# A change to a kernel

A Trainium2 kernel in Tile for eight cores. Each change is traced through the code before it is run; then its result is given, and at the end why.

## The inputs

From the reference program:

~~~python
kernel_name = 'mk_prb_d1_jaxref_r4_b561d4'
_drawn_inputs = setup_float32
def setup_float32(seed: int=0):
    np.random.seed(seed)
    _w = jnp.asarray
    def _L0_attn_setup():
        import jax, jax.numpy as jnp
        import numpy as np
        D_MODEL = 512
        NUM_HEADS = 16
        DK = D_MODEL // NUM_HEADS
        key = jax.random.key(0)
        kx, kq, kk, kv, ko = jax.random.split(key, 5)
        s = 1.0 / np.sqrt(D_MODEL)
        return {'x': jax.random.normal(kx, (4, 512, D_MODEL), dtype=jnp.float32), 'Wq': jax.random.normal(kq, (D_MODEL, D_MODEL), dtype=jnp.float32) * s, 'Wk': jax.random.normal(kk, (D_MODEL, D_MODEL), dtype=jnp.float32) * s, 'Wv': jax.random.normal(kv, (D_MODEL, D_MODEL), dtype=jnp.float32) * s, 'Wo': jax.random.normal(ko, (D_MODEL, D_MODEL), dtype=jnp.float32) * s}
    _L0_attn_in = _L0_attn_setup()
    def _L0_ffn_setup():
        import jax, jax.numpy as jnp
        import numpy as np
        B, S, H, I = (1, 64, 512, 1536)
        def _quantized_matmul(x, w, scale):
            wq = w.astype(jnp.float8_e4m3fn).astype(x.dtype)
            y = jnp.einsum('bsi,io->bso', x, wq)
            return y * scale
        key = jax.random.key(0)
        ks = jax.random.split(key, 7)
        return {'x': jax.random.normal(ks[0], (B, S, H), dtype=jnp.float32), 'gate_w': jax.random.normal(ks[1], (H, I), dtype=jnp.float32) * 0.02, 'up_w': jax.random.normal(ks[2], (H, I), dtype=jnp.float32) * 0.02, 'down_w': jax.random.normal(ks[3], (I, H), dtype=jnp.float32) * 0.02, 'gate_scale': jax.random.uniform(ks[4], (I,), dtype=jnp.float32, minval=0.5, maxval=1.5), 'up_scale': jax.random.uniform(ks[5], (I,), dtype=jnp.float32, minval=0.5, maxval=1.5), 'down_scale': jax.random.uniform(ks[6], (H,), dtype=jnp.float32, minval=0.5, maxval=1.5)}
    _L0_ffn_in = _L0_ffn_setup()
    _d = {'L0_attn_x': _L0_attn_in['x'], 'L0_attn_Wq': _L0_attn_in['Wq'], 'L0_attn_Wk': _L0_attn_in['Wk'], 'L0_attn_Wv': _L0_attn_in['Wv'], 'L0_attn_Wo': _L0_attn_in['Wo'], 'L0_ffn_gate_w': _L0_ffn_in['gate_w'], 'L0_ffn_up_w': _L0_ffn_in['up_w'], 'L0_ffn_down_w': _L0_ffn_in['down_w'], 'L0_ffn_gate_scale': _L0_ffn_in['gate_scale'], 'L0_ffn_up_scale': _L0_ffn_in['up_scale'], 'L0_ffn_down_scale': _L0_ffn_in['down_scale']}
    _x0 = _d['L0_attn_x']
    _d['L0_attn_x'] = jax.random.normal(jax.random.fold_in(jax.random.key(0), 1), (4, 1024, 512), dtype=_x0.dtype)
    del _x0
    return _d
def setup_float32(seed=0):
    import zlib
    import numpy as np
    out = dict(_drawn_inputs(seed))
    spreads = {}
    factors = {}
    for name, (base, spread) in spreads.items():
        noise = np.random.default_rng([zlib.crc32(name.encode()), seed]).standard_normal(out[name].shape)
        drawn = base * np.exp(spread * noise) if base else spread * noise
        out[name] = jnp.asarray(drawn.astype(out[name].dtype))
    for name, factor in factors.items():
        out[name] = (out[name] * factor).astype(out[name].dtype)
    return out
def setup_inputs():
    return {k: jnp.asarray(v).astype(jnp.bfloat16) for k, v in setup_float32(0).items()}
~~~

## The kernel

This version passes the check below.

~~~python
from concourse import mybir
import concourse.bass as bass
from concourse.masks import make_identity
BF = mybir.dt.bfloat16
F32 = mybir.dt.float32
I16 = mybir.dt.int16
ALU = mybir.AluOpType
ACT = mybir.ActivationFunctionType
GROUPS = [list(range(8))]
def input_shard_spec():
    return {
        "L0_attn_x": (("core_a", "core_b"), None, None),
        "L0_attn_Wq": ("hbm", None),
        "L0_attn_Wk": ("hbm", None),
        "L0_attn_Wv": ("hbm", None),
        "L0_ffn_gate_w": (("core_a", "core_b"), "hbm"),
        "L0_ffn_up_w": (("core_a", "core_b"), "hbm"),
        "L0_ffn_down_w": (("core_a", "core_b"), "hbm"),
        "L0_ffn_gate_scale": ("hbm",),
        "L0_ffn_up_scale": ("hbm",),
        "L0_ffn_down_scale": ("hbm",),
    }
ROUNDS = {
    0: [[(0, 0, 0, 512)], [(1, 128, 0, 384), (3, 384, 384, 128)], [(2, 256, 0, 256)]],
    1: [[(0, 0, 0, 512)], [(1, 0, 0, 512)], [(2, 0, 0, 512)], [(3, 0, 0, 512)], [(4, 0, 0, 512)],
        [(5, 128, 0, 384), (7, 384, 384, 128)], [(6, 256, 0, 256)]],
}
def kernel(tc, ins, outs):
    nc = tc.nc
    x = ins["L0_attn_x"]
    out = outs[0]
    pid = nc.partition_id()
    h = pid % 2
    peer = (pid + 1 - 2 * h).with_bounds(min_val=0, max_val=7)
    import contextlib
    with contextlib.ExitStack() as st:
        sb = st.enter_context(tc.tile_pool(name="sb", bufs=1))
        work = st.enter_context(tc.tile_pool(name="work", bufs=3))
        ppool = st.enter_context(tc.tile_pool(name="pp", bufs=7))
        ps = st.enter_context(tc.tile_pool(name="ps", bufs=3, space=bass.MemoryType.PSUM))
        pss = st.enter_context(tc.tile_pool(name="pss", bufs=1, space=bass.MemoryType.PSUM))
        psa = st.enter_context(tc.tile_pool(name="psa", bufs=1, space=bass.MemoryType.PSUM))
        early_st = contextlib.ExitStack()
        early = early_st.enter_context(tc.tile_pool(name="early", bufs=1))
        x_sb = sb.tile([128, 8, 512], BF, name="x_sb")
        for i in range(4):
            nc.sync.dma_start(out=x_sb[:, 2 * i:2 * i + 2, :],
                              in_=x[0, 256 * i:256 * i + 256, :].rearrange("(t p) d -> p t d", p=128))
        wnat = {}
        for n in ("Wq", "Wk", "Wv"):
            wnat[n] = early.tile([128, 2, 512], BF, name=n + "n")
            nc.scalar.dma_start(out=wnat[n][:], in_=ins["L0_attn_" + n][:, :].rearrange("(t p) d -> p t d", p=128))
        gl = early.tile([128, 768], BF, name="gl")
        ul = early.tile([128, 768], BF, name="ul")
        dl = early.tile([128, 3, 256], BF, name="dl")
        nc.gpsimd.dma_start(out=gl[:], in_=ins["L0_ffn_gate_w"][:, :])
        nc.gpsimd.dma_start(out=ul[:], in_=ins["L0_ffn_up_w"][:, :])
        nc.gpsimd.dma_start(out=dl[:], in_=ins["L0_ffn_down_w"][:, :].rearrange("(a p) d -> p a d", p=128))
        gsb = early.tile([128, 768], BF, name="gsb")
        usb = early.tile([128, 768], BF, name="usb")
        dsb = early.tile([128, 256], BF, name="dsb")
        nc.sync.dma_start(out=gsb[:], in_=ins["L0_ffn_gate_scale"][:].partition_broadcast(128))
        nc.sync.dma_start(out=usb[:], in_=ins["L0_ffn_up_scale"][:].partition_broadcast(128))
        nc.sync.dma_start(out=dsb[:], in_=ins["L0_ffn_down_scale"][:].partition_broadcast(128))
        won = early.tile([128, 4, 2, 256], BF, name="won")
        wo_v = ins["L0_attn_Wo"][:, :].rearrange("(t p) d -> p t d", p=128)
        nc.sync.dma_start(out=won[:, :, 0, :], in_=wo_v[:, :, bass.ds(h * 256, 256)])
        nc.sync.dma_start(out=won[:, :, 1, :], in_=wo_v[:, :, bass.ds((1 - h) * 256, 256)])
        ident = sb.tile([128, 128], BF, name="ident")
        make_identity(nc, ident[:])
        mhalf = sb.tile([128, 1], F32, name="mhalf")
        nc.gpsimd.memset(mhalf[:], -0.5)
        gq = sb.tile([128, 768], BF, name="gq")
        uq = sb.tile([128, 768], BF, name="uq")
        dq = sb.tile([128, 3, 256], BF, name="dq")
        gw = sb.tile([128, 8, 768], BF, name="gw")
        uw = sb.tile([128, 8, 768], BF, name="uw")
        dw = sb.tile([128, 8, 768], BF, name="dw")
        snd = [sb.tile([128, 256], BF, name=f"snd{j}") for j in range(4)]
        rcv = [sb.tile([128, 8, 256], BF, name=f"rcv{j}") for j in range(4)]
        osb = [sb.tile([128, 512], BF, name=f"osb{j}") for j in range(4)]
        og = [sb.tile([128, 8, 512], BF, name=f"og{j}") for j in range(4)]
        shared = [t[:] for t in (gw, uw, dw, *rcv, *og)]
        cc = st.enter_context(tc.collective(replica_groups=GROUPS, shared_outs=shared, sems=11))
        def bcast(dst, src, k):
            inc = cc.remote_dma_broadcast_einops(dst, src, remote_sem=cc.sems[k], repeat="R p f -> S p R f")
            cc.wait_inc(cc.sems[k], 16, acquire=[dst])
        ei = [0]
        def evac(dst, src):
            ei[0] += 1
            if ei[0] % 2:
                nc.vector.tensor_copy(dst, src)
            else:
                nc.scalar.copy(dst, src)
        wT = {}
        def transpose_w(n):
            wT[n] = sb.tile([128, 4, 256], BF, name=n + "T")
            for o in range(2):
                p = ps.tile([128, 4, 128], BF, name="tp", tag="ps")
                for k in range(4):
                    nc.tensor.transpose(p[:, k, :], wnat[n][:, o, 128 * k:128 * k + 128], ident[:])
                evac(wT[n][:, :, 128 * o:128 * o + 128], p[:])
        xnT = sb.tile([128, 4, 1024], BF, name="xnT")
        xown = sb.tile([128, 4, 4, 128], BF, name="xown")
        def ln(t):
            s6 = work.tile([128, 6], F32, name="s6")
            nc.vector.bn_stats(s6[:], x_sb[:, t, :])
            mv = work.tile([128, 2], F32, name="mv")
            nc.vector.bn_aggr(mv[:], s6[:])
            ve = work.tile([128, 1], F32, name="ve")
            nc.vector.tensor_scalar(ve[:], mv[:, 1:2], 1e-5, None, op0=ALU.add)
            rs = work.tile([128, 1], F32, name="rs")
            nc.gpsimd.tensor_tensor(rs[:], ve[:], mhalf[:], op=ALU.pow)
            xn = work.tile([128, 512], BF, name="xn")
            nc.vector.tensor_scalar(xn[:], x_sb[:, t, :], mv[:, 0:1], rs[:], op0=ALU.subtract, op1=ALU.mult)
            p = ps.tile([128, 4, 128], BF, name="tp", tag="ps")
            for k in range(4):
                nc.tensor.transpose(p[:, k, :], xn[:, 128 * k:128 * k + 128], ident[:])
            evac(xnT[:, :, 128 * t:128 * t + 128], p[:])
        QT = [sb.tile([128, 1024], BF, name=f"QT{g}") for g in range(2)]
        KT = [sb.tile([128, 1024], BF, name=f"KT{g}") for g in range(2)]
        V = sb.tile([128, 8, 8, 33], BF, name="V")
        nc.gpsimd.memset(V[:, :, :, 32:33], 1.0)
        def qk(n, dst, g, c):
            p = ps.tile([128, 512], F32, name="mm", tag="ps")
            for k in range(4):
                nc.tensor.matmul(p[:], lhsT=wT[n][:, k, 128 * g:128 * g + 128], rhs=xnT[:, k, 512 * c:512 * c + 512],
                                 start=(k == 0), stop=(k == 3))
            evac(dst[g][:, 512 * c:512 * c + 512], p[:])
        def vproj(t):
            p = ps.tile([128, 256], F32, name="mmv", tag="ps")
            for k in range(4):
                nc.tensor.matmul(p[:], lhsT=xnT[:, k, 128 * t:128 * t + 128], rhs=wT["Wv"][:, k, :],
                                 start=(k == 0), stop=(k == 3))
            evac(V[:, t, :, 0:32], p[:].rearrange("p (h d) -> p h d", h=8))
        MAGIC = float(1.5 * 2.0 ** 20)
        def quant(dst, src, scale, nm):
            e = early.tile([128, 768], I16, name="qe")
            nc.vector.tensor_scalar(e[:], src.bitcast(I16), 0x7F80, None, op0=ALU.bitwise_and)
            e2 = early.tile([128, 768], BF, name="qe2")
            nc.vector.tensor_scalar(e2[:], e[:].bitcast(BF), 2.0 ** -6, MAGIC, op0=ALU.max, op1=ALU.mult)
            t = early.tile([128, 768], F32, name="qt")
            nc.vector.tensor_tensor(t[:], src, e2[:], op=ALU.add)
            r = early.tile([128, 768], BF, name="qr")
            nc.vector.tensor_tensor(r[:], t[:], e2[:], op=ALU.subtract)
            rv = r[:].rearrange("p (a c) -> p a c", a=3) if nm == "d" else r[:]
            nc.vector.tensor_tensor(dst, rv, scale, op=ALU.mult)
        Pt = {}
        def scores(g, c):
            for ri, rnd in enumerate(ROUNDS[c]):
                s = pss.tile([128, 4, 512], F32, name="sc")
                for (kt, qo, po, w) in rnd:
                    for hh in range(4):
                        r = slice(32 * hh, 32 * hh + 32)
                        nc.tensor.matmul(s[:, hh, po:po + w], lhsT=KT[g][r, 128 * kt:128 * kt + 128],
                                         rhs=QT[g][r, 512 * c + qo:512 * c + qo + w], start=True, stop=True)
                wt = sum(z[3] for z in rnd)
                pt = ppool.tile([128, 4, 512], BF, name="pt")
                nc.scalar.activation(out=pt[:, :, 0:wt], in_=s[:, :, 0:wt], func=ACT.Exp, scale=float(32 ** -0.5))
                for (kt, qo, po, w) in rnd:
                    if kt >= 4 * c:
                        nc.gpsimd.affine_select(out=pt[:, :, po:po + 128], in_=pt[:, :, po:po + 128],
                                                pattern=[[0, 4], [1, 128]], compare_op=ALU.is_ge, fill=0.0,
                                                base=0, channel_multiplier=-1)
                    Pt[g, c, kt] = (pt, po - qo)
        an = {}
        def av(g, t):
            c = t // 4
            p = psa.tile([128, 4, 33], F32, name="av")
            for hh in range(4):
                for kt in range(t + 1):
                    pt, d = Pt[g, c, kt]
                    q0 = 128 * (t - 4 * c) + d
                    nc.tensor.matmul(p[:, hh, :], lhsT=pt[:, hh, q0:q0 + 128], rhs=V[:, kt, 4 * g + hh, :],
                                     start=(kt == 0), stop=(kt == t))
            rc = work.tile([128, 4, 1], F32, name="rc")
            nc.vector.reciprocal(rc[:], p[:, :, 32:33])
            a = work.tile([128, 4, 32], BF, name="an", bufs=12)
            an[g, t] = a
            nc.vector.tensor_tensor(a[:], p[:, :, 0:32], rc[:].to_broadcast([128, 4, 32]), op=ALU.mult)
        keep = {}
        ratt = {}
        def exchange(j):
            p = ps.tile([128, 2, 2, 128], BF, name="tpa", tag="ps")
            for b in range(2):
                for g in range(2):
                    nc.tensor.transpose(p[:, b, g, :], an[g, 2 * j + b][:].rearrange("p h d -> p (h d)"), ident[:])
            pv = p[:].rearrange("p b g q -> p b (g q)")
            keep[j] = late.tile([128, 256], BF, name=f"keep{j}")
            nc.vector.tensor_copy(snd[j][:].unsqueeze(1), pv[:, bass.ds(1 - h, 1), :])
            nc.vector.tensor_copy(keep[j][:].unsqueeze(1), pv[:, bass.ds(h, 1), :])
            bcast(rcv[j][:], snd[j][:], 3 + j)
            ratt[j] = late.tile([128, 256], BF, name=f"ratt{j}")
            nc.vector.tensor_copy(ratt[j][:].unsqueeze(1), rcv[j][:, bass.ds(peer, 1), :])
        hT = []
        gwv = gw[:].rearrange("p (k s) c -> p k s c", k=4)
        uwv = uw[:].rearrange("p (k s) c -> p k s c", k=4)
        dwv = dw[:].rearrange("p (r s) (a c) -> p r a s c", r=4, a=3)
        xo = xown[:].rearrange("p k j t -> p k (j t)")
        def ffn_h(m):
            hf, cc0 = m // 6, (m % 6) * 128
            pg = ps.tile([128, 512], F32, name="mmg", tag="ps")
            for k in range(4):
                nc.tensor.matmul(pg[:], lhsT=gwv[:, k, hf, cc0:cc0 + 128], rhs=xo[:, k, :], start=(k == 0), stop=(k == 3))
            pu = ps.tile([128, 512], F32, name="mmu", tag="ps")
            for k in range(4):
                nc.tensor.matmul(pu[:], lhsT=uwv[:, k, hf, cc0:cc0 + 128], rhs=xo[:, k, :], start=(k == 0), stop=(k == 3))
            th = work.tile([128, 512], F32, name="th", bufs=2)
            nc.scalar.activation(out=th[:], in_=pg[:], func=ACT.Tanh, scale=0.5)
            sg = work.tile([128, 512], F32, name="sg", bufs=2)
            nc.vector.scalar_tensor_tensor(sg[:], th[:], 1.0, pg[:], op0=ALU.add, op1=ALU.mult)
            nc.vector.scalar_tensor_tensor(hT[m][:], sg[:], 0.5, pu[:], op0=ALU.mult, op1=ALU.mult)
        def final(j):
            p = ps.tile([128, 512], F32, name="mmo", tag="ps")
            for m in range(12):
                nc.tensor.matmul(p[:].rearrange("p (s c) -> p s c", s=2), lhsT=hT[m][:, 128 * j:128 * j + 128],
                                 rhs=dwv[:, m // 3, m % 3, :, :], start=(m == 0), stop=False)
            for k in range(4):
                src = keep[j] if k < 2 else ratt[j]
                nc.tensor.matmul(p[:], lhsT=src[:, 128 * (k % 2):128 * (k % 2) + 128], rhs=WoT[:, k, :],
                                 start=False, stop=(k == 3))
            nc.vector.tensor_tensor(osb[j][:].unsqueeze(1), p[:].unsqueeze(1), x_sb[:, bass.ds(2 * j + h, 1), :], op=ALU.add)
            bcast(og[j][:], osb[j][:], 7 + j)
            ov = out[:, 256 * j:256 * j + 256, :].rearrange("b (s p) d -> p b s d", p=128)
            for q in range(2):
                nc.sync.dma_start(out=ov[:, :, q, :], in_=og[j][:].rearrange("p (b s) d -> p b s d", s=2)[:, :, q, :])
        transpose_w("Wq")
        transpose_w("Wk")
        for t in range(4):
            ln(t)
        for g in range(2):
            qk("Wq", QT, g, 0)
            qk("Wk", KT, g, 0)
        transpose_w("Wv")
        scores(0, 0)
        quant(gq[:], gl[:], gsb[:], "g")
        bcast(gw[:], gq[:], 0)
        quant(uq[:], ul[:], usb[:], "u")
        bcast(uw[:], uq[:], 1)
        for t in range(4):
            vproj(t)
        for t in range(4, 8):
            ln(t)
        scores(1, 0)
        for t in range(4):
            av(0, t)
        dlf = dl[:].rearrange("p a c -> p (a c)")
        quant(dq[:], dlf, dsb[:].unsqueeze(1).to_broadcast([128, 3, 256]), "d")
        bcast(dw[:], dq[:].rearrange("p a c -> p (a c)"), 2)
        for k in range(4):
            nc.vector.tensor_copy(xown[:, k].unsqueeze(2),
                                  xnT[:, k, :].rearrange("p (j s t) -> p j s t", j=4, s=2)[:, :, bass.ds(h, 1), :])
        WoT = sb.tile([128, 4, 512], BF, name="WoT")
        for o in range(4):
            p = ps.tile([128, 4, 128], BF, name="tp", tag="ps")
            wn = won[:, o].rearrange("p s c -> p (s c)")
            for k in range(4):
                nc.tensor.transpose(p[:, k, :], wn[:, 128 * k:128 * k + 128], ident[:])
            evac(WoT[:, :, 128 * o:128 * o + 128], p[:])
        early_st.close()
        late = st.enter_context(tc.tile_pool(name="late", bufs=1, reuse_waits="tile"))
        hT.extend(late.tile([128, 512], BF, name=f"hT{m}") for m in range(12))
        for g in range(2):
            qk("Wq", QT, g, 1)
            qk("Wk", KT, g, 1)
        for t in range(4, 8):
            vproj(t)
        for t in range(4):
            av(1, t)
        exchange(0)
        exchange(1)
        scores(0, 1)
        for m in range(0, 6):
            ffn_h(m)
        for t in range(4, 8):
            av(0, t)
        scores(1, 1)
        for m in range(6, 12):
            ffn_h(m)
        for t in range(4, 8):
            av(1, t)
        exchange(2)
        exchange(3)
        final(0)
        final(1)
        final(2)
        final(3)
~~~

## The check

Each version is built for the chip and then run in the instruction-level simulator with its race detector on. The run must end, and the outputs must be finite and agree with the reference within bounds. A version can fail by a data race, a semaphore race, a deadlock, NaN or inf, wrong values, a read of memory that it has not written, or a refusal by the build. The simulator fills memory that was never written with NaN and refuses most reads of bytes that still belong to an earlier tile. Tile gives a tile its slot at its first write; tiles of one tag take their slots in the order in which the code first writes them, while other ready work may be reordered; a deadlock over slots is found when the kernel is built.

## Change 1, to the kernel above

~~~diff
--- before.py
+++ after.py
@@ -1,6 +1,8 @@
+import contextlib
 from concourse import mybir
 import concourse.bass as bass
 from concourse.masks import make_identity
+from concourse.libnrt import PhysicalAddress, get_dma_mask_from_physical, logical_to_physical_core_id
 BF = mybir.dt.bfloat16
 F32 = mybir.dt.float32
 I16 = mybir.dt.int16
@@ -25,51 +27,70 @@
     1: [[(0, 0, 0, 512)], [(1, 0, 0, 512)], [(2, 0, 0, 512)], [(3, 0, 0, 512)], [(4, 0, 0, 512)],
         [(5, 128, 0, 384), (7, 384, 384, 128)], [(6, 256, 0, 256)]],
 }
+def phys_of(arm, r):
+    return logical_to_physical_core_id(arm.logical - arm.logical % 8 + r, arm.node_id_4, trn_type="TRN2")
+def route(arm, src, dst):
+    return get_dma_mask_from_physical(phys_of(arm, src), phys_of(arm, dst))
+def ones_in(mask):
+    return bin(mask).count("1")
 def kernel(tc, ins, outs):
+    with tc.manual_schedule(engines=None):
+        kernel_body(tc, ins, outs)
+def kernel_body(tc, ins, outs):
     nc = tc.nc
     x = ins["L0_attn_x"]
     out = outs[0]
-    pid = nc.partition_id()
-    h = pid % 2
-    peer = (pid + 1 - 2 * h).with_bounds(min_val=0, max_val=7)
-    import contextlib
     with contextlib.ExitStack() as st:
         sb = st.enter_context(tc.tile_pool(name="sb", bufs=1))
         work = st.enter_context(tc.tile_pool(name="work", bufs=3))
-        ppool = st.enter_context(tc.tile_pool(name="pp", bufs=7))
+        ppool = st.enter_context(tc.tile_pool(name="pp", bufs=10))
         ps = st.enter_context(tc.tile_pool(name="ps", bufs=3, space=bass.MemoryType.PSUM))
         pss = st.enter_context(tc.tile_pool(name="pss", bufs=1, space=bass.MemoryType.PSUM))
         psa = st.enter_context(tc.tile_pool(name="psa", bufs=1, space=bass.MemoryType.PSUM))
         early_st = contextlib.ExitStack()
         early = early_st.enter_context(tc.tile_pool(name="early", bufs=1))
         x_sb = sb.tile([128, 8, 512], BF, name="x_sb")
-        for i in range(4):
-            nc.sync.dma_start(out=x_sb[:, 2 * i:2 * i + 2, :],
-                              in_=x[0, 256 * i:256 * i + 256, :].rearrange("(t p) d -> p t d", p=128))
-        wnat = {}
-        for n in ("Wq", "Wk", "Wv"):
-            wnat[n] = early.tile([128, 2, 512], BF, name=n + "n")
-            nc.scalar.dma_start(out=wnat[n][:], in_=ins["L0_attn_" + n][:, :].rearrange("(t p) d -> p t d", p=128))
+        wnat = {n: early.tile([128, 2, 512], BF, name=n + "n") for n in ("Wq", "Wk", "Wv")}
+        def loadx(eng, t, n):
+            eng.dma_start(out=x_sb[:, t:t + n, :],
+                          in_=x[0, 128 * t:128 * (t + n), :].rearrange("(t p) d -> p t d", p=128))
+        def loadw(eng, n):
+            eng.dma_start(out=wnat[n][:], in_=ins["L0_attn_" + n][:, :].rearrange("(t p) d -> p t d", p=128))
+        loadx(nc.sync, 0, 1)
+        loadw(nc.scalar, "Wq")
+        loadx(nc.sync, 1, 1)
+        loadw(nc.scalar, "Wk")
+        loadx(nc.sync, 2, 1)
+        loadx(nc.sync, 3, 1)
         gl = early.tile([128, 768], BF, name="gl")
         ul = early.tile([128, 768], BF, name="ul")
         dl = early.tile([128, 3, 256], BF, name="dl")
-        nc.gpsimd.dma_start(out=gl[:], in_=ins["L0_ffn_gate_w"][:, :])
-        nc.gpsimd.dma_start(out=ul[:], in_=ins["L0_ffn_up_w"][:, :])
-        nc.gpsimd.dma_start(out=dl[:], in_=ins["L0_ffn_down_w"][:, :].rearrange("(a p) d -> p a d", p=128))
         gsb = early.tile([128, 768], BF, name="gsb")
         usb = early.tile([128, 768], BF, name="usb")
         dsb = early.tile([128, 256], BF, name="dsb")
-        nc.sync.dma_start(out=gsb[:], in_=ins["L0_ffn_gate_scale"][:].partition_broadcast(128))
-        nc.sync.dma_start(out=usb[:], in_=ins["L0_ffn_up_scale"][:].partition_broadcast(128))
-        nc.sync.dma_start(out=dsb[:], in_=ins["L0_ffn_down_scale"][:].partition_broadcast(128))
         won = early.tile([128, 4, 2, 256], BF, name="won")
         wo_v = ins["L0_attn_Wo"][:, :].rearrange("(t p) d -> p t d", p=128)
-        nc.sync.dma_start(out=won[:, :, 0, :], in_=wo_v[:, :, bass.ds(h * 256, 256)])
-        nc.sync.dma_start(out=won[:, :, 1, :], in_=wo_v[:, :, bass.ds((1 - h) * 256, 256)])
+        nc.sync.dma_start(out=gl[:], in_=ins["L0_ffn_gate_w"][:, :])
+        nc.sync.dma_start(out=gsb[:], in_=ins["L0_ffn_gate_scale"][:].partition_broadcast(128))
+        loadx(nc.sync, 4, 2)
+        loadw(nc.sync, "Wv")
+        nc.sync.dma_start(out=ul[:], in_=ins["L0_ffn_up_w"][:, :])
+        nc.sync.dma_start(out=usb[:], in_=ins["L0_ffn_up_scale"][:].partition_broadcast(128))
+        loadx(nc.sync, 6, 2)
+        nc.sync.dma_start(out=dl[:], in_=ins["L0_ffn_down_w"][:, :].rearrange("(a p) d -> p a d", p=128))
+        nc.sync.dma_start(out=dsb[:], in_=ins["L0_ffn_down_scale"][:].partition_broadcast(128))
         ident = sb.tile([128, 128], BF, name="ident")
         make_identity(nc, ident[:])
         mhalf = sb.tile([128, 1], F32, name="mhalf")
         nc.gpsimd.memset(mhalf[:], -0.5)
+        warm = sb.tile([128, 1], F32, name="warm")
+        nc.scalar.activation(out=warm[:], in_=mhalf[:], func=ACT.Exp)
+        V = sb.tile([128, 8, 8, 33], BF, name="V")
+        nc.gpsimd.memset(V[:, :, :, 32:33], 1.0)
+        pid = nc.partition_id()
+        h = pid % 2
+        nc.sync.dma_start(out=won[:, :, 0, :], in_=wo_v[:, :, bass.ds(h * 256, 256)])
+        nc.sync.dma_start(out=won[:, :, 1, :], in_=wo_v[:, :, bass.ds((1 - h) * 256, 256)])
         gq = sb.tile([128, 768], BF, name="gq")
         uq = sb.tile([128, 768], BF, name="uq")
         dq = sb.tile([128, 3, 256], BF, name="dq")
@@ -77,62 +98,66 @@
         uw = sb.tile([128, 8, 768], BF, name="uw")
         dw = sb.tile([128, 8, 768], BF, name="dw")
         snd = [sb.tile([128, 256], BF, name=f"snd{j}") for j in range(4)]
-        rcv = [sb.tile([128, 8, 256], BF, name=f"rcv{j}") for j in range(4)]
+        rcv = [sb.tile([128, 256], BF, name=f"rcv{j}") for j in range(4)]
         osb = [sb.tile([128, 512], BF, name=f"osb{j}") for j in range(4)]
         og = [sb.tile([128, 8, 512], BF, name=f"og{j}") for j in range(4)]
         shared = [t[:] for t in (gw, uw, dw, *rcv, *og)]
         cc = st.enter_context(tc.collective(replica_groups=GROUPS, shared_outs=shared, sems=11))
         def bcast(dst, src, k):
-            inc = cc.remote_dma_broadcast_einops(dst, src, remote_sem=cc.sems[k], repeat="R p f -> S p R f")
+            cc.remote_dma_broadcast_einops(dst, src, remote_sem=cc.sems[k], repeat="R p f -> S p R f")
             cc.wait_inc(cc.sems[k], 16, acquire=[dst])
-        ei = [0]
-        def evac(dst, src):
-            ei[0] += 1
-            if ei[0] % 2:
+        def send(arm, dst_ap, src_ap, k, dst):
+            me = arm.logical % 8
+            pa = PhysicalAddress.from_phys(phys_of(arm, dst))
+            cc.remote_dma(dst_ap, src_ap, remote_sem=cc.sems[k], pid=pa.pnc, routing_id=pa.rid,
+                          dma_engine_mask=route(arm, me, dst))
+        def evac(dst, src, eng):
+            if eng == "v":
                 nc.vector.tensor_copy(dst, src)
             else:
                 nc.scalar.copy(dst, src)
-        wT = {}
-        def transpose_w(n):
-            wT[n] = sb.tile([128, 4, 256], BF, name=n + "T")
-            for o in range(2):
-                p = ps.tile([128, 4, 128], BF, name="tp", tag="ps")
-                for k in range(4):
-                    nc.tensor.transpose(p[:, k, :], wnat[n][:, o, 128 * k:128 * k + 128], ident[:])
-                evac(wT[n][:, :, 128 * o:128 * o + 128], p[:])
+        wT = {n: sb.tile([128, 4, 256], BF, name=n + "T") for n in wnat}
+        WoT = sb.tile([128, 4, 512], BF, name="WoT")
+        def transpose4(dst, src, eng):
+            p = ps.tile([128, 4, 128], BF, name="tp", tag="ps")
+            for k in range(4):
+                nc.tensor.transpose(p[:, k, :], src[:, 128 * k:128 * k + 128], ident[:])
+            evac(dst, p[:], eng)
+        def transpose_w(n, o, eng):
+            transpose4(wT[n][:, :, 128 * o:128 * o + 128], wnat[n][:, o, :], eng)
+        def transpose_wo(o, eng):
+            transpose4(WoT[:, :, 128 * o:128 * o + 128], won[:, o].rearrange("p s c -> p (s c)"), eng)
         xnT = sb.tile([128, 4, 1024], BF, name="xnT")
         xown = sb.tile([128, 4, 4, 128], BF, name="xown")
-        def ln(t):
+        mvs, rss, xns = {}, {}, {}
+        def ln_stats(t):
             s6 = work.tile([128, 6], F32, name="s6")
             nc.vector.bn_stats(s6[:], x_sb[:, t, :])
-            mv = work.tile([128, 2], F32, name="mv")
+            mv = mvs[t] = work.tile([128, 2], F32, name="mv", bufs=4)
             nc.vector.bn_aggr(mv[:], s6[:])
             ve = work.tile([128, 1], F32, name="ve")
             nc.vector.tensor_scalar(ve[:], mv[:, 1:2], 1e-5, None, op0=ALU.add)
-            rs = work.tile([128, 1], F32, name="rs")
+            rs = rss[t] = work.tile([128, 1], F32, name="rs", bufs=4)
             nc.gpsimd.tensor_tensor(rs[:], ve[:], mhalf[:], op=ALU.pow)
-            xn = work.tile([128, 512], BF, name="xn")
-            nc.vector.tensor_scalar(xn[:], x_sb[:, t, :], mv[:, 0:1], rs[:], op0=ALU.subtract, op1=ALU.mult)
-            p = ps.tile([128, 4, 128], BF, name="tp", tag="ps")
-            for k in range(4):
-                nc.tensor.transpose(p[:, k, :], xn[:, 128 * k:128 * k + 128], ident[:])
-            evac(xnT[:, :, 128 * t:128 * t + 128], p[:])
+        def ln_norm(t):
+            xns[t] = work.tile([128, 512], BF, name="xn", bufs=4)
+            nc.vector.tensor_scalar(xns[t][:], x_sb[:, t, :], mvs[t][:, 0:1], rss[t][:], op0=ALU.subtract, op1=ALU.mult)
+        def ln_t(t, eng):
+            transpose4(xnT[:, :, 128 * t:128 * t + 128], xns[t][:], eng)
         QT = [sb.tile([128, 1024], BF, name=f"QT{g}") for g in range(2)]
         KT = [sb.tile([128, 1024], BF, name=f"KT{g}") for g in range(2)]
-        V = sb.tile([128, 8, 8, 33], BF, name="V")
-        nc.gpsimd.memset(V[:, :, :, 32:33], 1.0)
-        def qk(n, dst, g, c):
+        def qk(n, dst, g, lo, w, eng):
             p = ps.tile([128, 512], F32, name="mm", tag="ps")
             for k in range(4):
-                nc.tensor.matmul(p[:], lhsT=wT[n][:, k, 128 * g:128 * g + 128], rhs=xnT[:, k, 512 * c:512 * c + 512],
+                nc.tensor.matmul(p[:, 0:w], lhsT=wT[n][:, k, 128 * g:128 * g + 128], rhs=xnT[:, k, lo:lo + w],
                                  start=(k == 0), stop=(k == 3))
-            evac(dst[g][:, 512 * c:512 * c + 512], p[:])
-        def vproj(t):
+            evac(dst[g][:, lo:lo + w], p[:, 0:w], eng)
+        def vproj(t, eng):
             p = ps.tile([128, 256], F32, name="mmv", tag="ps")
             for k in range(4):
                 nc.tensor.matmul(p[:], lhsT=xnT[:, k, 128 * t:128 * t + 128], rhs=wT["Wv"][:, k, :],
                                  start=(k == 0), stop=(k == 3))
-            evac(V[:, t, :, 0:32], p[:].rearrange("p (h d) -> p h d", h=8))
+            evac(V[:, t, :, 0:32], p[:].rearrange("p (h d) -> p h d", h=8), eng)
         MAGIC = float(1.5 * 2.0 ** 20)
         def quant(dst, src, scale, nm):
             e = early.tile([128, 768], I16, name="qe")
@@ -146,24 +171,25 @@
             rv = r[:].rearrange("p (a c) -> p a c", a=3) if nm == "d" else r[:]
             nc.vector.tensor_tensor(dst, rv, scale, op=ALU.mult)
         Pt = {}
-        def scores(g, c):
-            for ri, rnd in enumerate(ROUNDS[c]):
-                s = pss.tile([128, 4, 512], F32, name="sc")
-                for (kt, qo, po, w) in rnd:
-                    for hh in range(4):
-                        r = slice(32 * hh, 32 * hh + 32)
-                        nc.tensor.matmul(s[:, hh, po:po + w], lhsT=KT[g][r, 128 * kt:128 * kt + 128],
-                                         rhs=QT[g][r, 512 * c + qo:512 * c + qo + w], start=True, stop=True)
-                wt = sum(z[3] for z in rnd)
-                pt = ppool.tile([128, 4, 512], BF, name="pt")
-                nc.scalar.activation(out=pt[:, :, 0:wt], in_=s[:, :, 0:wt], func=ACT.Exp, scale=float(32 ** -0.5))
-                for (kt, qo, po, w) in rnd:
-                    if kt >= 4 * c:
-                        nc.gpsimd.affine_select(out=pt[:, :, po:po + 128], in_=pt[:, :, po:po + 128],
-                                                pattern=[[0, 4], [1, 128]], compare_op=ALU.is_ge, fill=0.0,
-                                                base=0, channel_multiplier=-1)
-                    Pt[g, c, kt] = (pt, po - qo)
-        an = {}
+        def score_round(g, c, ri):
+            rnd = ROUNDS[c][ri]
+            s = pss.tile([128, 4, 512], F32, name="sc")
+            for (kt, qo, po, w) in rnd:
+                for hh in range(4):
+                    r = slice(32 * hh, 32 * hh + 32)
+                    nc.tensor.matmul(s[:, hh, po:po + w], lhsT=KT[g][r, 128 * kt:128 * kt + 128],
+                                     rhs=QT[g][r, 512 * c + qo:512 * c + qo + w], start=True, stop=True)
+            wt = sum(z[3] for z in rnd)
+            pt = ppool.tile([128, 4, 512], BF, name="pt")
+            nc.scalar.activation(out=pt[:, :, 0:wt], in_=s[:, :, 0:wt], func=ACT.Exp, scale=float(32 ** -0.5))
+            for (kt, qo, po, w) in rnd:
+                if kt >= 4 * c:
+                    nc.gpsimd.affine_select(out=pt[:, :, po:po + 128], in_=pt[:, :, po:po + 128],
+                                            pattern=[[0, 4], [1, 128]], compare_op=ALU.is_ge, fill=0.0,
+                                            base=0, channel_multiplier=-1)
+                Pt[g, c, kt] = (pt, po - qo)
+        RC = sb.tile([128, 2, 8, 4, 1], F32, name="RC")
+        an = sb.tile([128, 8, 2, 4, 32], BF, name="an")
         def av(g, t):
             c = t // 4
             p = psa.tile([128, 4, 33], F32, name="av")
@@ -173,115 +199,204 @@
                     q0 = 128 * (t - 4 * c) + d
                     nc.tensor.matmul(p[:, hh, :], lhsT=pt[:, hh, q0:q0 + 128], rhs=V[:, kt, 4 * g + hh, :],
                                      start=(kt == 0), stop=(kt == t))
-            rc = work.tile([128, 4, 1], F32, name="rc")
-            nc.vector.reciprocal(rc[:], p[:, :, 32:33])
-            a = work.tile([128, 4, 32], BF, name="an", bufs=12)
-            an[g, t] = a
-            nc.vector.tensor_tensor(a[:], p[:, :, 0:32], rc[:].to_broadcast([128, 4, 32]), op=ALU.mult)
+            nc.vector.reciprocal(RC[:, g, t], p[:, :, 32:33])
+            nc.vector.tensor_tensor(an[:, t, g], p[:, :, 0:32], RC[:, g, t].to_broadcast([128, 4, 32]), op=ALU.mult)
         keep = {}
-        ratt = {}
         def exchange(j):
             p = ps.tile([128, 2, 2, 128], BF, name="tpa", tag="ps")
             for b in range(2):
                 for g in range(2):
-                    nc.tensor.transpose(p[:, b, g, :], an[g, 2 * j + b][:].rearrange("p h d -> p (h d)"), ident[:])
+                    nc.tensor.transpose(p[:, b, g, :], an[:, 2 * j + b, g].rearrange("p h d -> p (h d)"), ident[:])
             pv = p[:].rearrange("p b g q -> p b (g q)")
             keep[j] = late.tile([128, 256], BF, name=f"keep{j}")
             nc.vector.tensor_copy(snd[j][:].unsqueeze(1), pv[:, bass.ds(1 - h, 1), :])
             nc.vector.tensor_copy(keep[j][:].unsqueeze(1), pv[:, bass.ds(h, 1), :])
-            bcast(rcv[j][:], snd[j][:], 3 + j)
-            ratt[j] = late.tile([128, 256], BF, name=f"ratt{j}")
-            nc.vector.tensor_copy(ratt[j][:].unsqueeze(1), rcv[j][:, bass.ds(peer, 1), :])
-        hT = []
+        def exchange_send(js):
+            for arm in tc.SwitchCoreId([mybir.EngineType.Pool], n=256):
+                me = arm.logical % 8
+                for j in js:
+                    send(arm, rcv[j][:], snd[j][:], 3 + j, me ^ 1)
+                for j in js:
+                    cc.wait_inc(cc.sems[3 + j], ones_in(route(arm, me ^ 1, me)), acquire=[rcv[j][:]])
         gwv = gw[:].rearrange("p (k s) c -> p k s c", k=4)
         uwv = uw[:].rearrange("p (k s) c -> p k s c", k=4)
         dwv = dw[:].rearrange("p (r s) (a c) -> p r a s c", r=4, a=3)
         xo = xown[:].rearrange("p k j t -> p k (j t)")
-        def ffn_h(m):
+        hT = []
+        pgs = {}
+        def take_own(k):
+            nc.vector.tensor_copy(xown[:, k].unsqueeze(2),
+                                  xnT[:, k, :].rearrange("p (j s t) -> p j s t", j=4, s=2)[:, :, bass.ds(h, 1), :])
+        def ffn_gate(m):
             hf, cc0 = m // 6, (m % 6) * 128
-            pg = ps.tile([128, 512], F32, name="mmg", tag="ps")
+            pgs[m] = pg = ps.tile([128, 512], F32, name="mmg", tag="ps")
             for k in range(4):
                 nc.tensor.matmul(pg[:], lhsT=gwv[:, k, hf, cc0:cc0 + 128], rhs=xo[:, k, :], start=(k == 0), stop=(k == 3))
-            pu = ps.tile([128, 512], F32, name="mmu", tag="ps")
-            for k in range(4):
-                nc.tensor.matmul(pu[:], lhsT=uwv[:, k, hf, cc0:cc0 + 128], rhs=xo[:, k, :], start=(k == 0), stop=(k == 3))
             th = work.tile([128, 512], F32, name="th", bufs=2)
             nc.scalar.activation(out=th[:], in_=pg[:], func=ACT.Tanh, scale=0.5)
-            sg = work.tile([128, 512], F32, name="sg", bufs=2)
+            sg = pgs[m] = work.tile([128, 512], F32, name="sg", bufs=2)
             nc.vector.scalar_tensor_tensor(sg[:], th[:], 1.0, pg[:], op0=ALU.add, op1=ALU.mult)
-            nc.vector.scalar_tensor_tensor(hT[m][:], sg[:], 0.5, pu[:], op0=ALU.mult, op1=ALU.mult)
+        def ffn_up(m):
+            hf, cc0 = m // 6, (m % 6) * 128
+            pu = ps.tile([128, 512], F32, name="mmu", tag="ps")
+            for k in range(4):
+                nc.tensor.matmul(pu[:], lhsT=uwv[:, k, hf, cc0:cc0 + 128], rhs=xo[:, k, :], start=(k == 0), stop=(k == 3))
+            nc.vector.scalar_tensor_tensor(hT[m][:], pgs[m][:], 0.5, pu[:], op0=ALU.mult, op1=ALU.mult)
         def final(j):
             p = ps.tile([128, 512], F32, name="mmo", tag="ps")
             for m in range(12):
                 nc.tensor.matmul(p[:].rearrange("p (s c) -> p s c", s=2), lhsT=hT[m][:, 128 * j:128 * j + 128],
                                  rhs=dwv[:, m // 3, m % 3, :, :], start=(m == 0), stop=False)
             for k in range(4):
-                src = keep[j] if k < 2 else ratt[j]
+                src = keep[j] if k < 2 else rcv[j]
                 nc.tensor.matmul(p[:], lhsT=src[:, 128 * (k % 2):128 * (k % 2) + 128], rhs=WoT[:, k, :],
                                  start=False, stop=(k == 3))
             nc.vector.tensor_tensor(osb[j][:].unsqueeze(1), p[:].unsqueeze(1), x_sb[:, bass.ds(2 * j + h, 1), :], op=ALU.add)
-            bcast(og[j][:], osb[j][:], 7 + j)
             ov = out[:, 256 * j:256 * j + 256, :].rearrange("b (s p) d -> p b s d", p=128)
-            for q in range(2):
-                nc.sync.dma_start(out=ov[:, :, q, :], in_=og[j][:].rearrange("p (b s) d -> p b s d", s=2)[:, :, q, :])
-        transpose_w("Wq")
-        transpose_w("Wk")
+            ogv = og[j][:].rearrange("p (b s) d -> p b s d", s=2)
+            for arm in tc.SwitchCoreId([mybir.EngineType.Pool, mybir.EngineType.SP], n=256):
+                me = arm.logical % 8
+                send(arm, og[j][:, me, :], osb[j][:], 7 + j, 0)
+                if me == 0:
+                    cc.wait_inc(cc.sems[7 + j], sum(ones_in(route(arm, r, 0)) for r in range(8)), acquire=[og[j][:]])
+                    for q in range(2):
+                        nc.sync.dma_start(out=ov[:, :, q, :], in_=ogv[:, :, q, :])
+        transpose_w("Wq", 0, "s")
+        transpose_w("Wk", 0, "s")
+        ln_stats(0)
+        ln_stats(1)
+        ln_norm(0)
+        ln_t(0, "s")
+        ln_stats(2)
+        ln_norm(1)
+        ln_t(1, "s")
+        qk("Wq", QT, 0, 0, 256, "s")
+        qk("Wk", KT, 0, 0, 256, "s")
+        ln_stats(3)
+        ln_norm(2)
+        ln_t(2, "s")
+        transpose_w("Wq", 1, "s")
+        ln_norm(3)
+        ln_t(3, "v")
+        qk("Wq", QT, 0, 256, 256, "v")
+        score_order = [(g, c, r) for c in range(2) for g in range(2) for r in range(len(ROUNDS[c]))]
+        clock = {"pe": 10.0, "act": 10.0, "dve": 10.0}
+        done = {}
+        class Unit:
+            def __init__(self, fn, pe, act=0.0, dve=0.0, needs=(), name=None, after=0.0):
+                self.fn, self.pe, self.act, self.dve, self.needs, self.name, self.after = fn, pe, act, dve, needs, name, after
+            def ready_at(self):
+                if any(n not in done for n in self.needs):
+                    return 1e9
+                return max([self.after] + [done[n] for n in self.needs])
+            def emit(self):
+                self.fn()
+                c = clock
+                c["pe"] = max(c["pe"], min(self.ready_at(), 1e8) if self.pe else c["pe"]) + self.pe
+                end = c["pe"]
+                if self.act:
+                    c["act"] = end = max(c["act"], end + 0.1) + self.act
+                if self.dve:
+                    c["dve"] = end = max(c["dve"], end + 0.1 if self.pe else 0) + self.dve
+                if self.name:
+                    done[self.name] = end + 0.15
+        U = Unit
+        for k in [("q", 0, 0), ("k", 0, 0)]:
+            done[k] = 0.0
+        qk("Wk", KT, 0, 256, 256, "s")
+        fillers = [
+            U(lambda: quant(gq[:], gl[:], gsb[:], "g"), 0, 0, 2.75, name="gq"),
+            U(lambda: bcast(gw[:], gq[:], 0), 0, needs=["gq"]),
+            U(lambda: transpose_w("Wk", 1, "s"), 0.27, 0.5, name="wk1"),
+            U(lambda: qk("Wq", QT, 1, 0, 512, "s"), 1.05, 0.6, name=("q", 1, 0)),
+            U(lambda: qk("Wk", KT, 1, 0, 512, "s"), 1.05, 0.6, needs=["wk1"], name=("k", 1, 0)),
+            U(lambda: quant(uq[:], ul[:], usb[:], "u"), 0, 0, 2.75, name="uq"),
+            U(lambda: bcast(uw[:], uq[:], 1), 0, needs=["uq"]),
+            U(lambda: transpose_w("Wv", 0, "s"), 0.27, 0.5, name="wv0"),
+            U(lambda: transpose_w("Wv", 1, "s"), 0.27, 0.5, name="wv1"),
+            U(lambda: (ln_stats(4), ln_stats(5), ln_norm(4)), 0, 0, 2.0, name="n4"),
+        ]
         for t in range(4):
-            ln(t)
+            fillers.append(U(lambda t=t: vproj(t, "v"), 0.54, 0, 0.35, needs=["wv1"], name=("v", t)))
+        fillers += [
+            U(lambda: (ln_stats(6), ln_norm(5)), 0, 0, 1.1, name="n5"),
+            U(lambda: ln_t(4, "s"), 0.27, 0.5, needs=["n4"], name="x4"),
+            U(lambda: (ln_stats(7), ln_norm(6)), 0, 0, 1.1, name="n6"),
+            U(lambda: ln_t(5, "s"), 0.27, 0.5, needs=["n5"], name="x5"),
+            U(lambda: ln_norm(7), 0, 0, 0.4, name="n7"),
+            U(lambda: ln_t(6, "s"), 0.27, 0.5, needs=["n6"], name="x6"),
+            U(lambda: ln_t(7, "s"), 0.27, 0.5, needs=["n7"], name="x7"),
+        ]
         for g in range(2):
-            qk("Wq", QT, g, 0)
-            qk("Wk", KT, g, 0)
-        transpose_w("Wv")
-        scores(0, 0)
-        quant(gq[:], gl[:], gsb[:], "g")
-        bcast(gw[:], gq[:], 0)
-        quant(uq[:], ul[:], usb[:], "u")
-        bcast(uw[:], uq[:], 1)
-        for t in range(4):
-            vproj(t)
+            fillers.append(U(lambda g=g: qk("Wq", QT, g, 512, 512, "v"), 1.05, 0, 0.6, needs=["x7"], name=("q", g, 1)))
+            fillers.append(U(lambda g=g: qk("Wk", KT, g, 512, 512, "v"), 1.05, 0, 0.6, needs=["x7"], name=("k", g, 1)))
+            if g == 0:
+                for k in range(4):
+                    fillers.append(U(lambda k=k: take_own(k), 0, 0, 0.35, needs=["x7"], name=("xo", k)))
         for t in range(4, 8):
-            ln(t)
-        scores(1, 0)
-        for t in range(4):
-            av(0, t)
-        dlf = dl[:].rearrange("p a c -> p (a c)")
-        quant(dq[:], dlf, dsb[:].unsqueeze(1).to_broadcast([128, 3, 256]), "d")
-        bcast(dw[:], dq[:].rearrange("p a c -> p (a c)"), 2)
-        for k in range(4):
-            nc.vector.tensor_copy(xown[:, k].unsqueeze(2),
-                                  xnT[:, k, :].rearrange("p (j s t) -> p j s t", j=4, s=2)[:, :, bass.ds(h, 1), :])
-        WoT = sb.tile([128, 4, 512], BF, name="WoT")
+            fillers.append(U(lambda t=t: vproj(t, "v"), 0.54, 0, 0.35, needs=["x7"], name=("v", t)))
+        fillers.append(U(lambda: quant(dq[:], dl[:].rearrange("p a c -> p (a c)"),
+                                       dsb[:].unsqueeze(1).to_broadcast([128, 3, 256]), "d"), 0, 0, 2.75,
+                         needs=[("k", 0, 1)], name="dq"))
+        fillers.append(U(lambda: bcast(dw[:], dq[:].rearrange("p a c -> p (a c)"), 2), 0, needs=["dq"]))
         for o in range(4):
-            p = ps.tile([128, 4, 128], BF, name="tp", tag="ps")
-            wn = won[:, o].rearrange("p s c -> p (s c)")
-            for k in range(4):
-                nc.tensor.transpose(p[:, k, :], wn[:, 128 * k:128 * k + 128], ident[:])
-            evac(WoT[:, :, 128 * o:128 * o + 128], p[:])
-        early_st.close()
-        late = st.enter_context(tc.tile_pool(name="late", bufs=1, reuse_waits="tile"))
-        hT.extend(late.tile([128, 512], BF, name=f"hT{m}") for m in range(12))
-        for g in range(2):
-            qk("Wq", QT, g, 1)
-            qk("Wk", KT, g, 1)
-        for t in range(4, 8):
-            vproj(t)
-        for t in range(4):
-            av(1, t)
-        exchange(0)
-        exchange(1)
-        scores(0, 1)
-        for m in range(0, 6):
-            ffn_h(m)
-        for t in range(4, 8):
-            av(0, t)
-        scores(1, 1)
-        for m in range(6, 12):
-            ffn_h(m)
-        for t in range(4, 8):
-            av(1, t)
-        exchange(2)
-        exchange(3)
-        final(0)
-        final(1)
-        final(2)
-        final(3)
+            fillers.append(U(lambda o=o: transpose_wo(o, "v"), 0.27, 0, 0.35, name=("wo", o)))
+        def open_late():
+            nonlocal late
+            early_st.close()
+            late = st.enter_context(tc.tile_pool(name="late", bufs=1, reuse_waits="tile"))
+            hT.extend(late.tile([128, 512], BF, name=f"hT{m}") for m in range(12))
+        late = None
+        fillers.append(U(open_late, 0, needs=["dq"] + [("wo", o) for o in range(4)], name="late"))
+        for m in range(12):
+            fillers.append(U(lambda m=m: ffn_gate(m), 1.05, 0.6, 0.6, needs=["late", ("xo", 3)], after=24.0, name=("fg", m)))
+            fillers.append(U(lambda m=m: ffn_up(m), 1.05, 0, 0.6, needs=["late", ("fg", m)], after=24.0))
+        avs = []
+        for c in range(2):
+            for g in range(2):
+                last = (g, c, len(ROUNDS[c]) - 1)
+                for t in range(4 * c, 4 * c + 4):
+                    need = [("p", g, c, kt) for kt in range(t + 1)] + [("v", kt) for kt in range(t + 1)]
+                    avs.append(U(lambda g=g, t=t: av(g, t), 0.1 * (t + 1) + 0.05, 0, 0.35, needs=need))
+        def pop_filler():
+            for L in (avs, fillers):
+                for u in L:
+                    if u.pe == 0 and u.ready_at() < 1e9:
+                        L.remove(u)
+                        return u
+                    if u.ready_at() <= clock["pe"]:
+                        L.remove(u)
+                        return u
+            best = min(avs + fillers, key=lambda u: u.ready_at(), default=None)
+            if best is not None and best.ready_at() < 1e9:
+                (avs if best in avs else fillers).remove(best)
+                return best
+            return None
+        exp_end = 0.0
+        for (g, c, r) in score_order:
+            need = [("q", g, c), ("k", g, c)]
+            while True:
+                ready = all(n in done for n in need) and clock["pe"] >= max([exp_end] + [done[n] for n in need]) - 0.3
+                if ready:
+                    break
+                u = pop_filler()
+                if u is None:
+                    break
+                u.emit()
+            w = sum(z[3] for z in ROUNDS[c][r])
+            score_round(g, c, r)
+            clock["pe"] = max(clock["pe"], exp_end + 0.1) + 0.2 + w / 512 * 0.27
+            clock["act"] = exp_end = max(clock["act"], clock["pe"] + 0.1) + 0.2 + w / 512 * 1.55
+            for z in ROUNDS[c][r]:
+                done["p", g, c, z[0]] = exp_end + 0.9
+        while True:
+            u = pop_filler()
+            if u is None:
+                break
+            u.emit()
+        assert not fillers and not avs
+        for j in range(4):
+            exchange(j)
+        exchange_send([0, 1, 2, 3])
+        for j in range(4):
+            final(j)
~~~

### Trace

1. Hunks in order.
 - Imports, `phys_of`, `route`, `ones_in`: physical core ids and DMA masks.
 - `kernel` wraps the body in `tc.manual_schedule(engines=None)`.
 - `ppool` goes from 7 to 10 slots; loads are split and reordered; `warm` is added; `V` and `pid` move.
 - `rcv[j]` shrinks to [128,256]; `send` uses `cc.remote_dma`; `evac` takes an engine letter.
 - `ln` splits into `ln_stats`, `ln_norm`, `ln_t`; mv, rs and xn get 4 slots.
 - `qk` takes a column range; `scores` becomes `score_round`; `RC` and `an` become whole tiles in `sb`.
 - `exchange` only fills snd and keep; `exchange_send` and `final` use `SwitchCoreId`; only core 0 stores `out`.
 - `ffn_h` splits into `ffn_gate` and `ffn_up`; tags th and sg keep `bufs=2`.
 - The straight body becomes a Python list scheduler with `clock`, `Unit` and `pop_filler`.

2. Space, bytes per partition, small tiles padded to 32.
 - sb: x_sb 8192, ident 256, mhalf and warm 64, V 4224, gq/uq/dq 4608, gw/uw/dw 36864, snd 2048, rcv 2048, osb 4096, og 32768, wT 6144, WoT 4096, xnT 8192, xown 4096, QT/KT 8192, RC 256, an 4096. Sum 130240.
 - early: 6144 + 4608 + 3072 + 512 + 4096 + 7680 = 26112. late is smaller, 14336, and follows it.
 - work: xn 4096, th 4096, sg 4096, small tiles 448: 12736. pp: 40960.
 - Total 210048. The Trainium skill's SBUF page gives about 208 KiB usable, 212992. The earlier kernel sums to about 209.8 thousand by the same count. It fits.
 - PSUM: ps 3, pss 4, psa 1, eight banks as before.

3. Are the new operands legal? `warm` is an Exp on an SBUF [128,1] tile written by the gpsimd memset before it. `RC[:, g, t]` and `an[:, t, g]` are [128,4,1] and [128,4,32], the old shapes. `nc.gpsimd.tensor_tensor` with pow still reads SBUF only. Nothing new puts a PSUM operand on GpSimd.

4. Are early tiles still read after `open_late` closes their pool? It needs "dq" and the four "wo" units. `pop_filler` scans in list order, so units without needs (gq, wk1, uq, wv0, wv1) cannot be overtaken by a later one that is ready. "dq" needs ("k",0,1), which needs x7. Every reader of wnat, gl, ul, dl and won is therefore emitted first.

5. Can qk for columns 512 to 1023 run before x4, x5 and x6 are written? It names only x7. The norms go on the modelled DVE clock in order n4 < n5 < n6 < n7, and x4 to x7 stand in that order, so whenever x7 can be popped the others were popped before. mv and xn have four slots for t=4..7, and t=0..3 were consumed in the prologue. Closed.

6. Exchange: all j are sent before any wait, each to `me ^ 1` on sem 3+j, with a wait of `ones_in(route(arm, me ^ 1, me))`, the mask the peer used. Each of the 11 semaphores has one use. For `final`, core 0 waits on the sum over r=0..7, its own send included. How `remote_dma` counts is not printed; the two sides agree with each other. Whether a store by core 0 alone suffices for the check is not printed either.

7. The rotating tag sg: `sg = pgs[m] = work.tile(..., name="sg", bufs=2)` is first written by DVE in `ffn_gate(m)` and last read by DVE in `ffn_up(m)`. Two gates may be open; a third needs up(0) first. Does the emission order respect this? The clock must be run, as it is plain Python.

8. First trips.
 - Round (0,0,0): pe 10.47, act 12.32.
 - Fillers gq, wk1, q10, uq, wv0 bring pe to 12.06; round (0,0,1) then leaves pe 12.89, act 15.67.
 - wv1, k10, n4 to n7 and wo0 to wo3 go out, then v0 at 16.32; round (0,0,2): pe 17.195, act 18.27.
 - v1, v2, round (1,0,0): pe 18.84. v3, x4 to x7, round (1,0,1): pe 21.26, act 24.44.
 - xo0 to xo3, av(0,0), av(1,0), av(0,1..3), q01, round (1,0,2): pe 24.885, act 25.96.

9. Middle trips.
 - k01, av(1,1), q11, round (0,1,0): pe 27.705.
 - av(1,2), av(1,3), k11, round (0,1,1): pe 30.125.
 - v4, v5, v6, round (0,1,2): pe 32.545, act 34.395, dve 32.195.
 - v7: pe 33.085. dq puts dve at 36.285. Then bcast dw and late, done at 33.235.
 - No av is ready, since av(0,4) needs kt 0..4. Gate 0: pe 34.285, act 34.995, dve 36.885, so ("fg",0) is 37.035.
 - Round (0,1,3): pe 34.965, act 36.815. The next round needs pe 36.515.

10. The deciding pops. At pe 34.965, up(0) is ready only at 37.035, so the scan skips it and takes gate 1: pe 36.015, dve 38.115. The next round still wants 36.515; up(0) still has 37.035; av(0,4) lacks kt 4. Gate 2 has its needs met and is taken. The emitted order is gate 0, gate 1, gate 2, up(0). The margins, 0.5 and 1.0, are far above float rounding.

11. Consequence. sg for m=2 wants the slot of sg for m=0. That slot is freed by `scalar_tensor_tensor(hT[0][:], pgs[0][:], ...)`, emitted later on the same DVE. If `manual_schedule(engines=None)` keeps each engine in written order, DVE stops at sg(2), waiting for an instruction behind it in its own in-order queue. If the scheduler were still free to reorder, up(0) could go first: pg0's PSUM slot is free after sg(0), so pu(0) fits. The argument's meaning is not printed, but the hand-built clock makes sense only if written order is kept.

12. Other places. pt has ten slots; the eleventh round reuses that of (0,0,0), whose readers av(0,0..3) are already emitted. The Pool waits of bcast stand in the same order on all cores, so they form no ring.

13. Weighing. The sg cycle is fixed in the program text under written order and would be met at build, before any value is computed. Unprinted remote counting and the core-0 store rank below it. The forecast is a deadlock over the two sg slots; the doubt is what `engines=None` means.

Verdict before the run: it deadlocks (chance of passing: 17 in 100).

### Result

The version deadlocked.

~~~text
concourse.bass_interp.DeadlockException: Deadlock detected!
Tile sg_764 (needed by I-765, InstTensorScalarPtr from kernel.py::238) is waiting for a slot of tag 'sg' (without tag= or offset=, a tile's tag is its name) of pool 'work' (bufs=2); all of that tag's slots are held by sg_739, sg_755.
Tile mmu_799 (needed by I-800, InstMatmult from kernel.py::243) is waiting for a slot of tag 'ps' of pool 'ps' (bufs=3); all of that tag's slots are held by mmg_757, mmu_774, mmu_780.
If the tiles on a line above must be live at the same time, raise bufs= for their tag or give some of them another tag.
Core 0, ins I-779, InstTensorScalarPtr from kernel.py::244 deadlocked waiting for instruction I-765, InstTensorScalarPtr from kernel.py::238 to start in instruction I-779
Core 0, ins I-785, InstTensorScalarPtr from kernel.py::244 deadlocked waiting for instruction I-779, InstTensorScalarPtr from kernel.py::244 to start in instruction I-785
Core 0, ins I-801, InstMatmult from kernel.py::243 deadlocked waiting for instruction I-800, InstMatmult from kernel.py::243 to start in instruction I-801
Core 0, ins I-802, InstMatmult from kernel.py::243 deadlocked waiting for instruction I-801, InstMatmult from kernel.py::243 to start in instruction I-802
Core 0, ins I-804, InstTensorScalarPtr from kernel.py::244 deadlocked waiting for instruction I-803, InstMatmult from kernel.py::243 to complete in instruction I-804
Core 0, ins I-804, InstTensorScalarPtr from kernel.py::244 deadlocked waiting for instruction I-765, InstTensorScalarPtr from kernel.py::238 to complete in instruction I-804
Core 0, ins I-804, InstTensorScalarPtr from kernel.py::244 deadlocked waiting for instruction I-785, InstTensorScalarPtr from kernel.py::244 to start in instruction I-804
Core 0, ins I-806, InstMatmult from kernel.py::200 deadlocked waiting for instruction I-803, InstMatmult from kernel.py::243 to start in instruction I-806
Core 0, ins I-807, InstMatmult from kernel.py::200 deadlocked waiting for ins
~~~

## Trying a fix

Steps 10 and 11 of the trace found this: sg_764 is gate 2's tile, sg_739 and sg_755 are those of gates 0 and 1, and I-779 is `ffn_up(0)`, behind I-765. A repair must emit `ffn_up(m - 2)` before `ffn_gate(m)`; more slots would not bound the lead.

~~~diff
--- before.py
+++ after.py
@@ -350,6 +350,7 @@
         fillers.append(U(open_late, 0, needs=["dq"] + [("wo", o) for o in range(4)], name="late"))
         for m in range(12):
-            fillers.append(U(lambda m=m: ffn_gate(m), 1.05, 0.6, 0.6, needs=["late", ("xo", 3)], after=24.0, name=("fg", m)))
-            fillers.append(U(lambda m=m: ffn_up(m), 1.05, 0, 0.6, needs=["late", ("fg", m)], after=24.0))
+            gate_needs = ["late", ("xo", 3)] + ([("fu", m - 2)] if m > 1 else [])
+            fillers.append(U(lambda m=m: ffn_gate(m), 1.05, 0.6, 0.6, needs=gate_needs, after=24.0, name=("fg", m)))
+            fillers.append(U(lambda m=m: ffn_up(m), 1.05, 0, 0.6, needs=["late", ("fg", m)], after=24.0, name=("fu", m)))
         avs = []
         for c in range(2):
~~~

Gate 2 now has an unmet need until up(0) is emitted, so two sg tiles suffice, and space is unchanged. The clock moves: recounted, av(0,4) to av(0,7) are all emitted before round (1,1,1), while pt is first reused from group (0,1) at (1,1,3). The needs form no cycle, so the final assert holds. The main doubt is what the deadlock hid: the counts of `remote_dma` and the stores by core 0 alone. Chance of passing: 66 in 100.

The patched version passed the check.

The run confirms that the added need removes the deadlock in the check. It prints no emission order, so the recount rests on the printed scheduler. The patched version was not run on a chip. The patch cures the fault: at most two gates stand before their ups. It gives up only a third gate ahead of its up. Raising `bufs` of `sg` to 3 would bring the space to 212096, still under about 208 KiB, but would leave the lead unbounded in the list scheduler. The order that the try says a repair must keep is a must only with two slots. The remote counts and core 0's store passed unchanged, though neither was tested alone.

## Why change 1 failed

Under fixed engine order, a tile's first write must not wait for a slot whose release depends on an instruction behind that write in the same engine's order, directly or through other engines. The message bears this out: instructions of one engine wait for the one before them "to start". The tag `sg` allows two gates ahead of their ups, and nothing in the list scheduler knew that bound. Before the change, `ffn_h` wrote and read `sg` in two consecutive DVE lines, so in the written order one was open at a time.

On a chip. The build stops while the instructions are being ordered, so no program exists and nothing reaches a chip.

The trace in hindsight. The trace's forecast was right, for the true cause: steps 9 and 10 ran the scheduler's clock, and recounting gives the same 34.965, 36.015 and 37.035.

False, step 12: "The Pool waits of bcast stand in the same order on all cores". `cc.wait_inc` there is only a declaration: it runs nothing and holds no engine, and this core's later accesses to the `acquire=` buffers wait.

Step 11 guessed the meaning of `engines=None`; the message settles that DVE kept written order. Step 6 left open the remote counting and the store by core 0 alone. The patched version keeps both unchanged and passed, so neither fails this check.

To carry over. When a fused step is split into a producer and a consumer that a build-time list scheduler places under fixed engine order, run that scheduler's clock by hand and count how many producers can be open before their consumers are emitted; where the first write and the releasing use stand on one engine, that count must not exceed `bufs` of the tag between them. On different engines a larger count is harmful only if the releasing use in turn waits for something behind the blocked write. A need that names the consumer that frees the slot puts the bound into the scheduler itself.
